# A change to a kernel

A Trainium2 kernel in raw Bass. Each change is traced through the code before it is run; then its result is given, and at the end why.

## The inputs

From the reference program:

~~~python
kernel_name = 'mk_adaln_attn_ffn_d1_seqx_r4_553b1d'
~~~

The reference program's inputs, by name, type and shape:

~~~text
x: float32 [8, 512, 256]
cond_1024: float32 [8, 256]
L0_cond_Wx: float32 [256, 256]
L0_cond_Wh: float32 [256, 256]
L0_cond_b: float32 [256]
L0_attn_A_log: float32 [64]
L0_attn_D: float32 [256]
L0_attn_C_re: float32 [256, 64]
L0_attn_C_im: float32 [256, 64]
L0_attn_log_dt: float32 [256]
L0_cond2_W_f: float32 [256, 256]
L0_cond2_b_f: float32 [256]
L0_cond2_W_i: float32 [256, 256]
L0_cond2_b_i: float32 [256]
L0_cond2_W_h: float32 [256, 256]
L0_cond2_b_h: float32 [256]
L0_ffn_router_w: float32 [256, 16]
L0_ffn_router_b: float32 [16]
L0_ffn_w_gate: float32 [16, 256, 352]
L0_ffn_w_up: float32 [16, 256, 352]
L0_ffn_w_down: float32 [16, 352, 256]
L0_ffn_sw_gate: float32 [256, 352]
L0_ffn_sw_up: float32 [256, 352]
L0_ffn_sw_down: float32 [352, 256]
~~~

## The kernel

This version passes the check below. Parts that the changes do not touch are left out, as marked.

~~~python
from contextlib import ExitStack
import concourse.bass as bass
from concourse import mybir
F32 = mybir.dt.float32
I32 = mybir.dt.int32
BF16 = mybir.dt.bfloat16
F32R = mybir.dt.float32r
ACT = mybir.ActivationFunctionType
ALU = mybir.AluOpType
AX = mybir.AxisListType
P = 128
B, S, D = 8, 512, 256
C = D // P
TB = S // P
R = B * TB
Q = 32
J = P // Q
W = D // J
FILL = 256
G = 8
NST = 64
NH = NST // Q
NG = D // J
CG = 4
NCH = NG // CG
F = 352
FT = [(0, 128), (128, 128), (256, 96)]
NE, K = 16, 2
CAP = int(-(-1.25 * B * S * K // NE))
CT = CAP // P
HALF = CAP // 2
DX = D + 1
XG = 2 * CT * DX
EW = 2 * C * F + 3 * D
N = B * S
NOWHERE = 2 * K * N
PIECES = 8
BACK = 4
EPS = 1e-8
WARM = 8
TURNS = [[(0, t, 6, t) for t in range(4)], [(1, t, 7, t) for t in range(4)], [(c, 4, 6, c) for c in range(2)]]
FIRST = ((0, 2), (1, 3), (4, 5))
EARLY = 2
def build(nc, x_tok, x_steps, h0_rec, h0_gate, wx_d, wh_d, b_rec_d, a_bc_d, a_q_d, dt_bc_d, dt_q_d, c_q_d, d_k_d,
          gate_w, gate_b, router_w, router_b, sh_gate, sh_up, sh_down, ex_gate, ex_up, ex_down,
          ident_d, consts_d, iota_t_d, tri_d, resets_d, iota_e_d, rows_to_d, out, stage):
    k_pad = nc.dram_tensor("k_pad", [D, 2 * P], F32).ap()
    slots_in = nc.dram_tensor("slots_in", [NE * CAP, DX], F32).ap()
    results = nc.dram_tensor("results", [K * N, D], F32).ap()
    with ExitStack() as ctx:
        def sb(name, shape, dt=F32):
            return ctx.enter_context(nc.sbuf_tensor(name, shape, dt))
        def sem(name):
            return ctx.enter_context(nc.semaphore(name))
# ... lines 55 to 70 left out
        rw = sb("rw", [P, C, NE])
        rb = sb("rb", [P, NE])
        ident = sb("ident", [P, P])
        consts = sb("consts", [P, 8])
# ... lines 75 to 86 left out
        big = shared.enter_context(nc.sbuf_tensor("big", [P, R * D], F32))
        uT = big[:, :].rearrange("p (k t b) -> p k t b", k=C, b=B)
        hidT = big[:, :].rearrange("p (c r t) -> p c r t", c=C, t=P)
        tok = shared.enter_context(nc.sbuf_tensor("tok", [P, R * DX], F32))
        u_tok = tok[:, 0:R * D].rearrange("p (g j r) -> p g j r", j=J, r=R)
        hid_tok = tok[:, :].rearrange("p (r d) -> p r d", d=DX)
        mid = shared.enter_context(nc.sbuf_tensor("mid", [P, R * D], F32))
        x1T = mid[:, :].rearrange("p (c r t) -> p c r t", c=C, t=P)
        arena = shared.enter_context(nc.sbuf_tensor("arena", [P, 11776], F32))
        def part(at, shape):
            n = 1
            for s in shape:
                n *= s
            v = arena[:, at:at + n]
            if len(shape) == 2:
                return v.rearrange("p (a b) -> p a b", a=shape[0])
            if len(shape) == 3:
                return v.rearrange("p (a b c) -> p a b c", a=shape[0], b=shape[1])
            if len(shape) == 4:
                return v.rearrange("p (a b c d) -> p a b c d", a=shape[0], b=shape[1], c=shape[2])
            return v
        tp = part(0, [2, CG, J, P + NST])
        qx = part(6144, [2, CG * NH, P])
# ... lines 110 to 121 left out
        lgT = part(8000, [2, 512])
        swg = part(9100, [C, F])
        swu = part(9804, [C, F])
        swd = part(10508, [3, D])
        sact3 = mid[:, 6416:7952].rearrange("p (f t) -> p f t", f=3)
        ssil = part(8000, [2, 512])
# ... lines 128 to 136 left out
        def place(name, shape, dt=F32R):
            return ctx.enter_context(nc.sbuf_tensor(name, shape, dt))
# ... lines 139 to 154 left out
        ps = ctx.enter_context(nc.psum_tensor("ps", [P, 8, 512], F32))
# ... lines 156 to 172 left out
        s_ew = [sem("s_ew0"), sem("s_ew1")]
        s_xg = [sem("s_xg0"), sem("s_xg1")]
        block = ctx.enter_context(nc.Block())
        first = ((wx, wx_d), (tri, tri_d), (brow, b_rec_d), (wh, wh_d), (h0r, h0_rec))
        loads = ((a_q, a_q_d), (dt_q, dt_q_d), (a_bc, a_bc_d),
                 (dt_bc, dt_bc_d), (c_q, c_q_d), (d_k, d_k_d), (consts, consts_d), (iota_t, iota_t_d))
        late = ((ident, ident_d), (h0g, h0_gate), (gw, gate_w), (gb, gate_b), (rw, router_w), (rb, router_b),
                (resets, resets_d), (iota_e, iota_e_d), (rows_to, rows_to_d))
        FIRST_LOADED, LOADED, LATE = 16 * len(first), 16 * len(loads), 16 * len(late)
        def sums_at(group, t):
            return ps[:, 2 * group + t % 2, t // 2 * W:(t // 2 + 1) * W]
        def u_out(engine, copy, half, done):
            for n in range(half, 2 * C * TB, 2):
                tb, k, bq = n // (2 * C), n // 2 % C, n % 2
                engine.wait_ge(s_utr, n + 1)
                for j in range(J):
                    last = copy(u_tok[:, Q * k:Q * k + Q, j, :].rearrange("p g (b t) -> p g b t", t=TB)[:, :, 4 * bq:4 * bq + 4, tb],
                                ps[:, 2 + n % 4, :].rearrange("p (b j g) -> p j g b", b=4, j=J)[:, j])
                last.then_inc(done, 1)
        @block.sync
        def _(sp):
# ... lines 194 to 203 left out
            def ahead(i, z):
                sp.wait_ge(s_xdone, 2 * i + z + 1)
                sp.dma_start(xst[:, z], x_steps[bass.ds(2 * i + 2 + z, 1)].rearrange("o p k t b -> (o p) k t b")).then_inc(s_xs[z], 16)
# ... lines 207 to 224 left out
            def toeplitz(z, chunk):
                for g in range(CG):
                    sp.dma_start(tp[:, z, g, :, 0:P], kt[:, :, bass.ds(chunk * CG + g, 1), :].rearrange("p j o t -> p j (o t)")).then_inc(s_t0[z], 16)
            for z in range(2):
                toeplitz(z, z)
# ... lines 230 to 240 left out
            if stage == 2:
                sp.wait_ge(s_hid, 2 * B)
                sp.dma_start(out.rearrange("p r d -> p (r d)"), big[:]).then_inc(s_out, 16)
                sp.wait_ge(s_out, 16)
                return
            sp.wait_ge(s_x1, NCH)
            sp.dma_start(swg, sh_gate).then_inc(s_sw, 16)
            sp.dma_start(swu, sh_up).then_inc(s_sw, 16)
            sp.dma_start(swd, sh_down).then_inc(s_sw, 16)
            def weights(z, e):
                sp.dma_start(gate_of(ew[:, z]), ex_gate[bass.ds(e, 1)].rearrange("o p c f -> (o p) c f")).then_inc(s_ew[z], 16)
                sp.dma_start(up_of(ew[:, z]), ex_up[bass.ds(e, 1)].rearrange("o p c f -> (o p) c f")).then_inc(s_ew[z], 16)
                sp.dma_start(down_of(ew[:, z]), ex_down[bass.ds(e, 1)].rearrange("o p c f -> (o p) c f")).then_inc(s_ew[z], 16)
            def inputs(z, e):
                sp.dma_start(xg[:, z], slots_in[bass.ds(e * CAP, CAP)].rearrange("(t p) d -> p t d", p=P)).then_inc(s_xg[z], 16)
# ... lines 256 to 279 left out
        def _(pool):
# ... lines 281 to 283 left out
            def decay_args(z, chunk, done):
                d = dta_q[:, bass.ds(CG * chunk, CG), :].rearrange("p g h -> p (g h)")
                pool.tensor_tensor(qx[:, z], d.unsqueeze(2).to_broadcast([P, CG * NH, P]), iota_t[:].unsqueeze(1).to_broadcast([P, CG * NH, P]), ALU.mult).then_inc(done, 1)
            def power_args(z, chunk):
                pool.tensor_tensor(tp[:, z, :, :, P:P + NST].rearrange("p g j n -> p (g j) n"), dt_bc[:, bass.ds(CG * chunk, CG), :].rearrange("p g j -> p (g j)").unsqueeze(2).to_broadcast([P, CG * J, NST]),
                                   a_bc[:].unsqueeze(1).to_broadcast([P, CG * J, NST]), ALU.mult).then_inc(s_pa, 1)
            pool.wait_ge(s_const, LOADED)
            pool.wait_ge(s_dta, 1)
            decay_args(0, 0, s_kq)
            zeros = zero[:, 0:C * G * B].rearrange("p (k t b) -> p k t b", k=C, b=B)
            def keep(i, half):
                group = hring[:, G * half:G * half + G][:, ::-1].rearrange("p t k b -> p k t b")
                pool.wait_ge(s_zero, 1)
                pool.wait_ge(s_h, 4 * G * i + 2 * G * half + 2 * G + 2)
                pool.tensor_tensor(uT[:, :, bass.ds(i * (-2 * G) + (S - G - G * half), G), :], group, zeros, ALU.add).then_inc(s_hist, 1)
            with pool.Fori(0, NCH - 1) as i:
                keep(i, 0)
                pool.wait_ge(s_zero, 1)
                pool.wait_ge(s_kmm, i + 1)
                decay_args(0, i + 1, s_kq)
                keep(i, 1)
            with pool.Fori(NCH - 1, S // G // 2) as i:
                for half in range(2):
                    keep(i, half)
            pool.wait_ge(s_kmm, NCH)
            pool.wait_ge(s_dtm, 4)
            power_args(0, 0)
            power_args(1, 1)
            decay_args(0, 0, s_qa)
            decay_args(1, 1, s_qa)
            def conv_args(s, z):
                pool.wait_ge(s_zero, 1)
                pool.wait_ge(s_tmm, s + 1)
                power_args(z, s + 2)
                pool.wait_ge(s_zero, 1)
                pool.wait_ge(s_qmm, 2 * s + 2)
                decay_args(z, s + 2, s_qa)
            with pool.Fori(0, NCH // 2 - 1) as i:
                for z in range(2):
                    conv_args(2 * i + z, z)
            if stage == 1:
                return
            def gate_products(n, b, z):
# ... lines 327 to 329 left out
                pool.wait_ge(s_r, n + 1)
                pool.tensor_tensor(v(4), v(0), v(2), ALU.mult).then_inc(s_ap, 1)
                if started:
                    pool.wait_ge(s_zero, 1)
                    pool.wait_ge(s_cs, n - 1)
                pool.tensor_tensor(v(5), v(1), v(2), ALU.mult).then_inc(s_ip, 1)
                pool.wait_ge(s_zero, 1)
                pool.wait_ge(s_ip, n + 1)
                pool.wait_ge(s_fic, 3 * n + 3)
                pool.tensor_tensor(v(5), v(5), v(3), ALU.mult).then_inc(s_new, 1)
                if started:
                    hidden_sum(n - 2, b - 1, z)
                if started or n == 1:
                    scaled_new(n - 1, 1 - z)
            def scaled_new(n, z):
                pool.wait_ge(s_zero, 1)
                pool.wait_ge(s_q, n + 1)
                pool.wait_ge(s_new, n + 1)
                pool.tensor_tensor(gbuf[:, z, 5], gbuf[:, z, 5], gbuf[:, z, 7], ALU.mult).then_inc(s_w, 1)
            def hidden_sum(n, b, z):
                pool.wait_ge(s_zero, 1)
                pool.wait_ge(s_cs, n + 1)
                pool.tensor_tensor(hidT[:, z, bass.ds(TB * b, TB), :].rearrange("p r t -> p (r t)"), gbuf[:, z, 7], gbuf[:, z, 6], ALU.add).then_inc(s_hid, 1)
            for z in range(2):
                gate_products(z, 0, z)
# ... lines 355 to 362 left out
            def add_hidden(b):
                for c in range(C):
                    pool.wait_ge(s_hev, 2 * b + c + 1)
                    pool.tensor_tensor(xtok[:, 4 * b:4 * b + 4, c * P:(c + 1) * P], xtok[:, 4 * b:4 * b + 4, c * P:(c + 1) * P],
                                       hid_tok[:, 4 * b:4 * b + 4, c * P:(c + 1) * P], ALU.add).then_inc(s_hadd, 1)
            def early_products(b):
                for f, (f0, fw) in enumerate(FT):
                    pool.wait_ge(s_ssil, 3 * b + f + 1)
                    if b >= 1:
                        pool.wait_ge(s_sdn, b)
                    pool.tensor_tensor(sact3[0:fw, f], early_sil[0:fw, f], early_up[0:fw, f], ALU.mult).then_inc(s_sact, 1)
            early_products(0)
            for b in range(B // 2):
# ... lines 376 to 382 left out
            for k in range(K):
# ... lines 384 to 387 left out
                for r in range(R):
                    pool.indirect_dma_start(out=slots_in[:, :], out_offset=bass.IndirectOffsetOnAxis(ap=idx[:, k, r:r + 1], axis=0),
                                            in_=hid_tok[:, r, :], in_offset=None, bounds_check=NE * CAP - 1, oob_is_err=False).then_inc(s_sc, 16)
            def weights_lo(i, z, wait):
                pool.wait_ge(s_zero, 1)
                pool.wait_ge(s_whi, 2 * i + z + 1)
                if wait:
                    pool.wait_ge(s_edn, 10 * i + 5 * z - 5)
                pool.tensor_tensor(ew_lo[z][:], ew[:, z], ew_hi[:, z].bitcast(F32), ALU.subtract).then_inc(s_wlo, 1)
            def expert(i, z, first, more):
# ... lines 398 to 405 left out
                for t in range(CT):
                    pool.wait_ge(s_eev, 10 * i + 5 * z + t + 1)
                    pool.wait_ge(s_zero, 1)
                    pool.indirect_dma_start(out=results[:, :], out_offset=bass.IndirectOffsetOnAxis(ap=dest[:, z, t:t + 1], axis=0),
                                            in_=yo[:, z, t], in_offset=None, bounds_check=K * N - 1, oob_is_err=False).then_inc(s_yst[z], 16)
            pool.wait_ge(s_yz, 16 * NCH)
            weights_lo(0, 0, False)
# ... lines 413 to 416 left out
        def _(pe):
# ... lines 418 to 420 left out
            def keep_up(columns):
                nc.tensor.matmul(ps[:, 6, 0:columns], zero16[:, 0:P], zero16[:, 0:columns], start=True, stop=True)
            def kernel_sums(piece):
                half, h = piece // NH, piece % NH
                at = slice(half * P // 2, (half + 1) * P // 2)
                for j in range(CG):
                    last = nc.tensor.matmul(ps[Q * j:Q * j + J, 4, at], cblk[:, j, h], qx[:, 0, NH * j + h, at], start=piece == 0, stop=h == NH - 1,
                                            skip_group_check=True, tile_position=(0, Q * j))
                if piece == 2 * NH - 1:
                    last.then_inc(s_kmm, 1)
            def xpart(bank, t):
                for k in range(C):
                    for j in range(J):
                        nc.tensor.matmul(sums_at(bank, t)[Q * j:Q * j + B], xst[:, bank, k, t], wx[:, k, j * W:(j + 1) * W],
                                         start=t < 2 and k == 0, stop=False, skip_group_check=True, tile_position=(0, Q * j))
                for j in range(J):
                    last = nc.tensor.matmul(sums_at(bank, t)[Q * j:Q * j + B], tri[0:1, 1, 0:B], brow[:, j * W:(j + 1) * W],
                                            start=False, stop=False, skip_group_check=True, tile_position=(0, Q * j))
                return last
# ... lines 440 to 446 left out
            def steps(i, bank, more, kernel):
                for t in range(G):
                    n = bank * G + t
                    for k in range(C):
                        pe.wait_ge(s_h, 4 * G * i + 2 * n + k + 1)
                        for j in range(J):
                            last = nc.tensor.matmul(sums_at(bank, t)[Q * j:Q * j + B], hring[:, (n - 1) % (2 * G), k], wh[:, k, j * W:(j + 1) * W],
                                                    start=False, stop=True, skip_group_check=True, tile_position=(0, Q * j))
                    last.then_inc(s_sum, 1)
                    if more:
                        if t == 0:
                            pe.wait_ge(s_xs[1 - bank], 16 * i + 16 + 16 * bank)
                        last = xpart(1 - bank, t)
                        if t == G - 1:
                            last.then_inc(s_xdone, 1)
                    if kernel and 11 <= n < 11 + 2 * NH:
                        if n == 11:
                            pe.wait_ge(s_ps0, 1)
                            pe.wait_ge(s_kqe, i + 1)
                            pe.wait_ge(s_kc, i + 1)
                        kernel_sums(n - 11)
                        continue
                    keep_up(FILL if more else 512)
            IT = S // G // 2
# ... lines 471 to 490 left out
            def own_block(s, z, wait):
                pe.wait_ge(s_ust, s + 1)
                pe.wait_ge(s_pe, s + 1)
                pe.wait_ge(s_t0[z], 8 * CG * (s - z) + 16 * CG)
                for g in range(CG):
                    if wait and g % 2 == 0:
                        pe.wait_ge(s_y, 2 * s - 3 + g // 2)
                    o = (g % 2) * (P + NST)
# ... lines 499 to 505 left out
            def carried(s, z):
                pe.wait_ge(s_ps0, 1)
                pe.wait_ge(s_xc, s + 1)
                pe.wait_ge(s_qe, s + 1)
                for g in range(CG):
                    o = (g % 2) * (P + NST)
# ... lines 512 to 518 left out
            def by_time(s, z, wait):
                pe.wait_ge(s_y, 2 * s + 2)
                if wait:
                    pe.wait_ge(s_x1, s - 1)
                for g in range(CG):
                    last = nc.tensor.transpose(ps[:, 4 + z, g * P:(g + 1) * P], ysb[:, z, g], ident[:])
                last.then_inc(s_ytr, 1)
                keep_up(512)
# ... lines 527 to 543 left out
            if stage == 1:
                return
            def x1_turned(b):
                for c in range(C):
                    if b >= 4:
                        pe.wait_ge(s_hev, 2 * (b - 4) + c + 1)
                    elif b >= 1:
                        pe.wait_ge(s_x1ev, 2 * (b - 1) + c + 1)
                    for tb in range(TB):
                        last = nc.tensor.transpose(ps[:, 6 + c, tb * P:(tb + 1) * P], xtok[:, 4 * b + tb, c * P:(c + 1) * P], ident[:])
                    last.then_inc(s_x1tr, 1)
            def hid_turned(b):
                pe.wait_ge(s_hid, 2 * b + 2)
                for c in range(C):
                    if b + 3 < B:
                        pe.wait_ge(s_x1ev, 2 * (b + 3) + c + 1)
                    else:
                        pe.wait_ge(s_hev, 2 * (b - 1) + c + 1)
                    for tb in range(TB):
                        last = nc.tensor.transpose(ps[:, 6 + c, tb * P:(tb + 1) * P], hidT[:, c, 4 * b + tb, :], ident[:])
                    last.then_inc(s_htr, 1)
            pe.wait_ge(s_x1, NCH)
            x1_turned(0)
            for b in range(B):
                if b + 1 < B:
                    x1_turned(b + 1)
                pe.wait_ge(s_x1ev, 2 * b + 2)
                for z in range(2):
                    if b >= 1:
                        pe.wait_ge(s_fic, 3 * (2 * b + z) - 3)
                    for q in range(3):
                        for c in range(C):
                            last = nc.tensor.matmul(ps[:, 3 * z + q, :], gw[:, q, c, z * P:(z + 1) * P], x1T[:, c, 4 * b:4 * b + 4, :].rearrange("p r t -> p (r t)"), start=c == 0, stop=c == C - 1)
                    last.then_inc(s_gmm, 1)
                if 2 <= b < B - 1:
                    hid_turned(b - 2)
            if stage == 2:
                return
            pe.wait_ge(s_sw, 48)
            def shared_gate_up(b, f, gate, up):
                f0, fw = FT[f]
                for w, bank in ((swg, gate), (swu, up)):
                    for c in range(C):
                        last = nc.tensor.matmul(ps[0:fw, bank, :], w[:, c, f0:f0 + fw], hidT[:, c, 4 * b:4 * b + 4, :].rearrange("p r t -> p (r t)"), start=c == 0, stop=c == C - 1)
                last.then_inc(s_smm, 1)
            def shared_down(b):
                pe.wait_ge(s_sact, 3 * b + 3)
                if b >= 1:
                    pe.wait_ge(s_sacc, b)
                for tb in range(TB):
                    for f, (f0, fw) in enumerate(FT):
                        last = nc.tensor.matmul(ps[:, 4 + tb // 2, (tb % 2) * D:(tb % 2 + 1) * D], sact3[0:fw, f, tb * P:(tb + 1) * P], swd[0:fw, f], start=f == 0, stop=f == 2)
                last.then_inc(s_sdn, 1)
            pe.wait_ge(s_fic, 6 * B - 3)
            shared_gate_up(0, 0, *FIRST[0])
            hid_turned(B - 3)
            pe.wait_ge(s_fic, 6 * B)
            for f in range(1, 3):
                shared_gate_up(0, f, *FIRST[f])
            hid_turned(B - 2)
            hid_turned(B - 1)
            pe.wait_ge(s_hev, 2 * B)
            for b in range(B):
                for c in range(C):
                    last = nc.tensor.matmul(ps[Q * (b % J):Q * (b % J) + NE, 6 + b // J, :].rearrange("p (r t) -> p r t", r=TB), rw[:, c], hidT[:, c, 4 * b:4 * b + 4, :],
                                            start=c == 0, stop=c == C - 1, tile_position=(0, Q * (b % J)))
            last.then_inc(s_lg, 1)
            pe.wait_ge(s_lge, 1)
            for q in range(2):
                for tb in range(TB):
                    last = nc.tensor.transpose(ps[:, 6 + q, tb * P:(tb + 1) * P], lgT[:, q, tb * P:(tb + 1) * P], ident[:])
            last.then_inc(s_ltr, 1)
            def inputs_turned(i, z, units):
                pe.wait_ge(s_xg[z], 16 * i + 16)
                for u in units:
                    if u == 2:
                        pe.wait_ge(s_xev, 6 * i + 3 * z + 1)
                    for c, t, bank, at in TURNS[u]:
                        last = nc.tensor.transpose(ps[:, bank, at * P:(at + 1) * P], xg[:, z, t, c * P:(c + 1) * P], ident[:])
                    last.then_inc(s_xtr, 1)
            def shared_next(b, f):
                nf = 3 * b + f
                if nf - 2 < 3 * EARLY:
                    pe.wait_ge(s_ssil, nf - 1)
                else:
                    pe.wait_ge(s_sact, nf - 1)
                shared_gate_up(b, f, nf % 2, 2 + nf % 2)
            for b in range(B):
                if b >= 1:
                    shared_next(b, 1)
                    shared_next(b, 2)
                if b == 1:
                    pe.wait_ge(s_cnt, 1)
                    for h in range(2):
                        last = nc.tensor.matmul(ps[:, 6 + h, :], tri[:, h], rt[:, 9], start=True, stop=True)
                    last.then_inc(s_rank, 1)
                if b + 1 < B:
                    shared_next(b + 1, 0)
                if b == 0:
                    pe.wait_ge(s_ssil, 3)
                if b == B - 1:
                    inputs_turned(0, 0, (0, 1))
                shared_down(b)
            def expert(i, z, first, more):
                pe.wait_ge(s_xev, 6 * i + 3 * z + 3)
                pe.wait_ge(s_wlo, 2 * i + z + 1)
                for m in range(6):
                    hf, f = m // 3, m % 3
                    f0, fw = FT[f]
# ... lines 653 to 662 left out
                for t in range(CT):
                    pe.wait_ge(s_elo, 12 * i + 6 * z + (3 if (t + 1) * P <= HALF else 6))
                    if not (first and t < 2):
                        pe.wait_ge(s_eev, 10 * i + 5 * z + t - 1)
# ... lines 667 to 681 left out
        def _(act):
            act.preload_act_table(ACT.Tanh)
            act.wait_ge(s_const, LOADED)
            nc.scalar.activation(a_bc[:], a_bc[:], ACT.Exp).then_inc(s_dtm, 1)
            nc.scalar.activation(a_q[:], a_q[:], ACT.Exp).then_inc(s_dtm, 1)
            nc.scalar.activation(dt_bc[:], dt_bc[:], ACT.Exp).then_inc(s_dtm, 1)
            nc.scalar.activation(dt_q[:], dt_q[:], ACT.Exp).then_inc(s_dtm, 1)
            act.wait_ge(s_dta, 1)
            nc.scalar.activation(lam[:], dta_q[:], ACT.Exp, scale=-float(P)).then_inc(s_lam, 1)
            def steps(i, kernel):
                for n in range(2 * G):
                    if n % G == 0:
                        act.wait_ge(s_hist, 2 * i + n // G + 1)
                    for k in range(C):
                        act.wait_ge(s_zt, 4 * G * i + 2 * n + k + 1)
                        nc.scalar.activation(hring[:, n, k], zt[:, n % 2, k * Q:k * Q + B], ACT.Tanh).then_inc(s_h, 1)
                    if kernel and 2 <= n < 2 + CG * NH:
                        if n == 2:
                            act.wait_ge(s_kq, i + 1)
                        last = nc.scalar.activation(qx[:, 0, n - 2], qx[:, 0, n - 2], ACT.Exp, scale=-1.0)
                        if n == 1 + CG * NH:
                            last.then_inc(s_kqe, 1)
            with act.Fori(0, NCH) as i:
                steps(i, True)
            with act.Fori(NCH, S // G // 2) as i:
                steps(i, False)
            u_out(act, lambda to, v: nc.scalar.activation(to, v, ACT.Copy), 1, s_uea)
            def powers(s, z):
                act.wait_ge(s_pa, s + 1)
                nc.scalar.activation(tp[:, z, :, :, P:P + NST], tp[:, z, :, :, P:P + NST], ACT.Exp, scale=consts[:, 4:5]).then_inc(s_pe, 1)
            def decays(s, z):
                act.wait_ge(s_qa, s + 1)
                nc.scalar.activation(qx[:, z], qx[:, z], ACT.Exp, scale=-1.0).then_inc(s_qe, 1)
            def sums_out(s, z, hb, wait):
                if wait and hb == 0:
                    act.wait_ge(s_ytr, s - 1)
                act.wait_ge(s_qmm, 2 * s + hb + 1)
                nc.scalar.activation(ysb[:, z, 2 * hb:2 * hb + 2], ps[:, 2 * z + hb, 0:2 * (P + NST)].rearrange("p (g t) -> p g t", g=2)[:, :, 0:P], ACT.Copy).then_inc(s_y, 1)
            for z in range(2):
                powers(z, z)
                decays(z, z)
            for s in range(2):
                sums_out(s, s, 0, False)
                powers(s + 2, s)
                sums_out(s, s, 1, False)
                decays(s + 2, s)
            with act.Fori(1, NCH // 2 - 1) as i:
                for z in range(2):
                    sums_out(2 * i + z, z, 0, True)
                    powers(2 * i + z + 2, z)
# ... lines 732 to 739 left out
            def x1_out(b):
                for c in range(C):
                    act.wait_ge(s_zero, 1)
                    act.wait_ge(s_x1tr, 2 * b + c + 1)
                    nc.scalar.activation(x1T[:, c, bass.ds(TB * b, TB), :], ps[:, 6 + c, :].rearrange("p (r t) -> p r t", r=TB), ACT.Copy).then_inc(s_x1ev, 1)
            def gates(n, z, wait):
                act.wait_ge(s_gmm, n + 1)
                if wait:
                    act.wait_ge(s_new, n - 1)
                for q, function in enumerate((ACT.Sigmoid, ACT.Sigmoid, ACT.Identity)):
                    nc.scalar.activation(gbuf[:, z, q if q < 2 else 3], ps[:, 3 * z + q, :], function, bias=gb[:, q, z:z + 1]).then_inc(s_fic, 1)
            def hid_out(b):
                for c in range(C):
                    act.wait_ge(s_zero, 1)
                    act.wait_ge(s_htr, 2 * b + c + 1)
                    nc.scalar.activation(hid_tok[:, bass.ds(TB * b, TB), c * P:(c + 1) * P], ps[:, 6 + c, :].rearrange("p (r d) -> p r d", r=TB), ACT.Copy).then_inc(s_hev, 1)
            x1_out(0)
            x1_out(1)
            for z in range(2):
                gates(z, z, False)
            x1_out(2)
            for z in range(2):
                gates(2 + z, z, True)
            with act.Fori(2, B - 1) as b:
                x1_out(b + 1)
                for z in range(2):
                    gates(2 * b + z, z, True)
                hid_out(b - 2)
            for z in range(2):
                gates(2 * B - 2 + z, z, True)
            hid_out(B - 3)
            if stage == 2:
                return
            def shared_silu(nf):
                fw = FT[nf % 3][1]
                act.wait_ge(s_smm, nf + 1)
                if nf >= 3 * EARLY:
                    act.wait_ge(s_sact, nf - 1)
                    nc.scalar.activation(ssil[0:fw, nf % 2], ps[0:fw, nf % 2, :], ACT.Silu).then_inc(s_ssil, 1)
                    return
                if nf >= 3:
                    act.wait_ge(s_sact, nf - 2)
                gate, up = FIRST[nf] if nf < 3 else (nf % 2, 2 + nf % 2)
                nc.scalar.activation(early_sil[0:fw, nf % 3], ps[0:fw, gate, :], ACT.Silu)
                nc.scalar.activation(early_up[0:fw, nf % 3], ps[0:fw, up, :], ACT.Copy).then_inc(s_ssil, 1)
            for nf in range(3):
                shared_silu(nf)
            hid_out(B - 2)
            hid_out(B - 1)
            act.wait_ge(s_lg, 1)
            act.wait_ge(s_hid, 2 * B)
            nc.scalar.activation(lgT, ps[:, 6:8, :], ACT.Copy).then_inc(s_lge, 1)
            act.wait_ge(s_z, 1)
            nc.scalar.activation(rt[:, 1], rt[:, 1], ACT.Exp).then_inc(s_e, 1)
            act.preload_act_table(ACT.Silu)
            def weights_hi(i, z, parts):
                if 0 in parts:
                    act.wait_ge(s_ew[z], 48 * i + 48)
                for p in parts:
                    at = (gate_of, up_of, down_of)[p]
                    last = nc.scalar.activation(at(ew_hi[:, z]), at(ew[:, z]), ACT.Copy)
                if 2 in parts:
                    last.then_inc(s_whi, 1)
            def inputs_hi(i, z, units):
                for u in units:
                    act.wait_ge(s_xtr, 6 * i + 3 * z + u + 1)
                    c, t, bank, at = TURNS[u][0]
                    n = len(TURNS[u])
                    if u < 2:
                        ins = nc.scalar.activation(xgT_hi[:, u, 0:n * P], ps[:, bank, 0:n * P], ACT.Copy)
                    else:
                        ins = nc.scalar.activation(xgT_hi[:, :, t * P:(t + 1) * P], ps[:, bank, at * P:(at + n) * P].rearrange("p (c t) -> p c t", c=C), ACT.Copy)
                    ins.then_inc(s_xhi, 1)
            def expert(i, z, first, more):
                def product_hi(m):
                    hf, f = m // 3, m % 3
                    fw = FT[f][1]
                    act.wait_ge(s_eact, 12 * i + 6 * z + m + 1)
                    nc.scalar.activation(eact_hi[0:fw, f, hf * HALF:(hf + 1) * HALF], eprod[0:fw, m % 2], ACT.Copy).then_inc(s_ehi, 1)
                def results_out(t):
                    act.wait_ge(s_edn, 10 * i + 5 * z + t + 1)
                    if t == 0 and not isinstance(i, int) or t == 0 and i > 0:
                        act.wait_ge(s_yst[z], 16 * CT * i)
                    nc.scalar.activation(yo[:, z, t], ps[:, 4 + (z + t) % 2, 0:D], ACT.Copy).then_inc(s_eev, 1)
                for m in range(6):
                    fw = FT[m % 3][1]
                    act.wait_ge(s_emm, 12 * i + 6 * z + m + 1)
                    if not (first and m < 2):
                        act.wait_ge(s_eact, 12 * i + 6 * z + m - 1)
                    nc.scalar.activation(esil[0:fw, m % 2], ps[0:fw, m % 2, 0:HALF], ACT.Silu).then_inc(s_esil, 1)
                    if m >= 1:
                        product_hi(m - 1)
                    if more and 1 <= m <= 3:
                        weights_hi(i + z, 1 - z, (m - 1,))
                product_hi(5)
                if more:
                    inputs_hi(i + z, 1 - z, (0, 1))
                for t in range(CT):
                    results_out(t)
                    if more and t == 2:
                        inputs_hi(i + z, 1 - z, (2,))
            for nf in range(3, 3 * B):
                if nf == 3 * B - 2:
                    act.wait_ge(s_sc, 16 * R * K)
                    weights_hi(0, 0, (0, 1, 2))
                shared_silu(nf)
            inputs_hi(0, 0, (0, 1, 2))
            for z in range(2):
                expert(0, z, z == 0, True)
            with act.Fori(1, NE // 2 - 1) as i:
                for z in range(2):
# ... lines 851 to 854 left out
        def _(dve):
            chain = [0]
            def link(ins):
                ins.then_inc(s_c, 1)
                chain[0] = chain[0] + 1
                dve.wait_ge(s_c, chain[0])
# ... lines 861 to 865 left out
            dve.wait_ge(s_dtm, 4)
            nc.vector.tensor_tensor(dta_q[:], dt_q[:].unsqueeze(2).to_broadcast([P, NG, NH]), a_q[:].unsqueeze(1).to_broadcast([P, NG, NH]), ALU.mult).then_inc(s_dta, 1)
            def kernel_states(i):
                c = c_q[:, bass.ds(CG * i, CG), :].rearrange("p g h -> p (g h)")
                nc.vector.tensor_tensor(cblk.rearrange("p g h j -> p (g h) j"), c.unsqueeze(2).to_broadcast([P, CG * NH, J]), consts[:, 0:J].unsqueeze(1).to_broadcast([P, CG * NH, J]), ALU.mult).then_inc(s_kc, 1)
            def kernel_out(i):
                dve.wait_ge(s_kmm, i + 1)
                dve.wait_ge(s_kst, 16 * CG * i + 16)
                nc.vector.tensor_scalar(ksb[:, 1:P], ps[:, 4, 1:P], 1.0, None, ALU.mult)
                nc.vector.tensor_tensor(ksb[:, 0:1], ps[:, 4, 0:1], d_k[:, bass.ds(i, 1)], ALU.add).then_inc(s_kev, 1)
            IT = S // G // 2
            def turn(i, n):
                dve.wait_ge(s_sum, 2 * G * i + n + 1)
                bank, t = n // G, n % G
                for k in range(C):
                    nc.vector.transpose(zt[:, n % 2, k * Q:(k + 1) * Q], sums_at(bank, t)[:, k * Q:(k + 1) * Q]).then_inc(s_zt, 1)
            def steps(i, kernel):
                for n in range(2 * G):
                    turn(i, n)
                    if kernel and n == 4:
                        kernel_states(i)
                    if kernel and n == 15:
                        kernel_out(i)
# ... lines 889 to 893 left out
            def states(z, chunk):
                nc.vector.tensor_scalar(ust[:, z].rearrange("p g j r -> p (g j r)"), u_tok[:, bass.ds(CG * chunk, CG)].rearrange("p g j r -> p (g j r)"), 1.0, None, ALU.mult).then_inc(s_ust, 1)
            def carry(chunk, z):
                dve.wait_ge(s_tmm, chunk + 1)
# ... lines 898 to 906 left out
                cv = c_q[:, bass.ds(CG * chunk, CG), :].rearrange("p g h -> p (g h)").unsqueeze(2).unsqueeze(3).to_broadcast([P, CG * NH, B, TB - 1])
                nc.vector.tensor_tensor(xc[:, z].rearrange("p n (b t) -> p n b t", t=TB)[:, :, :, 1:TB], sv[:, :, :, 0:TB - 1], cv, ALU.mult).then_inc(s_xc, 1)
            def add_x(chunk, z):
                dve.wait_ge(s_ytr, chunk + 1)
                for j in range(J):
                    xv = xtok[:, :, bass.ds(NG * j + CG * chunk, CG)].rearrange("p r g -> p g r")
                    last = nc.vector.tensor_tensor(xv, ps[:, 4 + z, :].rearrange("p (g j r) -> p j g r", g=CG, j=J)[:, j], xv, ALU.add)
                last.then_inc(s_x1, 1)
# ... lines 915 to 917 left out
            PER = 5
# ... lines 919 to 940 left out
            def sums(n, z):
                dve.wait_ge(s_w, n + 1)
                nc.vector.tensor_tensor_scan(gbuf[:, z, 7], gbuf[:, z, 5], zeros, 0.0, ALU.add, ALU.add).then_inc(s_cs, 1)
            def divide(n, z):
                v = lambda m: gbuf[:, z, m]
                dve.wait_ge(s_fic, 3 * n + 2)
                link(nc.vector.scalar_tensor_tensor(v(2), v(0), EPS, v(1), ALU.add, ALU.add))
                nc.vector.reciprocal(v(2), v(2)).then_inc(s_r, 1)
            def products(n, b, z):
                v = lambda m: gbuf[:, z, m]
                dve.wait_ge(s_ap, n + 1)
                link(nc.vector.tensor_scalar(v(4), v(4), EPS, None, ALU.add))
                nc.vector.tensor_tensor_scan(v(7)[:, ::-1], v(4)[:, ::-1], zeros, 1.0, ALU.mult, ALU.add).then_inc(s_q, 1)
                nc.vector.tensor_tensor_scan(v(6), v(4), zeros, h0g[:, z, bass.ds(b, 1)], ALU.mult, ALU.add)
            base = chain[0]
# ... lines 956 to 971 left out
            def shared_sum(b):
                dve.wait_ge(s_sdn, b + 1)
                dve.wait_ge(s_hadd, 2 * b + 2)
                for q in range(2):
                    last = nc.vector.tensor_tensor(xtok[:, 4 * b + 2 * q:4 * b + 2 * q + 2, :], ps[:, 4 + q, :].rearrange("p (r d) -> p r d", r=2), xtok[:, 4 * b + 2 * q:4 * b + 2 * q + 2, :], ALU.add)
                last.then_inc(s_sacc, 1)
            v = lambda m: rt[:, m].rearrange("p (r e) -> p r e", e=NE)
            row = lambda m: sm[:, m]
            wide = lambda m: sm[:, m].unsqueeze(2).to_broadcast([P, R, NE])
            each = lambda a: a.unsqueeze(1).to_broadcast([P, R, NE])
            dve.wait_ge(s_ltr, 1)
            for q in range(2):
                for tb in range(TB):
                    last = nc.vector.tensor_tensor(v(0).rearrange("p (b t) e -> p b t e", t=TB)[:, J * q:J * q + J, tb], ps[:, 6 + q, tb * P:(tb + 1) * P].rearrange("p (j e) -> p j e", j=J)[:, :, 0:NE],
                                                   rb[:].unsqueeze(1).to_broadcast([P, J, NE]), ALU.add)
            link(last)
            link(nc.vector.tensor_reduce(row(0), v(0), AX.X, ALU.max))
            nc.vector.tensor_tensor(v(1), v(0), wide(0), ALU.subtract).then_inc(s_z, 1)
            dve.wait_ge(s_e, 1)
            link(nc.vector.tensor_reduce(row(1), v(1), AX.X, ALU.add))
            link(nc.vector.reciprocal(row(2), row(1)))
            link(nc.vector.tensor_tensor(v(2), v(1), wide(2), ALU.mult))
            for k in range(K):
# ... lines 995 to 1022 left out
                link(nc.vector.tensor_tensor(row(15), row(14), row(13), ALU.add))
                last = nc.vector.tensor_copy(idx[:, k], row(15))
            last.then_inc(s_idx, 1)
            for b in range(1, B):
                if b >= EARLY:
                    for f, (f0, fw) in enumerate(FT):
                        nf = 3 * b + f
                        dve.wait_ge(s_ssil, nf + 1)
                        dve.wait_ge(s_sdn, b)
                        nc.vector.tensor_tensor(sact3[0:fw, f], ssil[0:fw, nf % 2], ps[0:fw, 2 + nf % 2, :], ALU.mult).then_inc(s_sact, 1)
                if b < B - 1:
                    shared_sum(b)
            def inputs_lo(i, z):
                for u, tiles in enumerate(TURNS):
                    dve.wait_ge(s_xhi, 6 * i + 3 * z + u + 1)
                    c, t, bank, at = tiles[0]
                    n = len(tiles)
                    if u < 2:
                        ins = nc.vector.tensor_tensor(xgT_lo[:, u, 0:n * P], ps[:, bank, 0:n * P], xgT_hi[:, u, 0:n * P].bitcast(F32), ALU.subtract)
                    else:
                        ins = nc.vector.tensor_tensor(xgT_lo[:, :, t * P:(t + 1) * P], ps[:, bank, at * P:(at + n) * P].rearrange("p (c t) -> p c t", c=C),
                                                      xgT_hi[:, :, t * P:(t + 1) * P].bitcast(F32), ALU.subtract)
                    ins.then_inc(s_xev, 1)
            def expert(i, z, first, more):
                def product_lo(m):
                    hf, f = m // 3, m % 3
                    fw = FT[f][1]
                    dve.wait_ge(s_ehi, 12 * i + 6 * z + m + 1)
                    at = slice(hf * HALF, (hf + 1) * HALF)
                    nc.vector.tensor_tensor(eact_lo[0:fw, f, at], eprod[0:fw, m % 2], eact_hi[0:fw, f, at].bitcast(F32), ALU.subtract).then_inc(s_elo, 1)
                for m in range(6):
                    fw = FT[m % 3][1]
                    dve.wait_ge(s_esil, 12 * i + 6 * z + m + 1)
                    if not (first and m < 2):
                        dve.wait_ge(s_elo, 12 * i + 6 * z + m - 1)
                    nc.vector.tensor_tensor(eprod[0:fw, m % 2], esil[0:fw, m % 2], ps[0:fw, 2 + m % 2, 0:HALF], ALU.mult).then_inc(s_eact, 1)
                    if m >= 1:
                        product_lo(m - 1)
# ... lines 1061 to 1072 left out
            for g in range(R // BACK):
                dve.wait_ge(s_back[g], 16 * K)
                for k in range(K):
                    for r in range(BACK * g, BACK * g + BACK):
                        if k >= 1:
                            dve.wait_ge(s_comb, K * BACK * g + (k - 1) * BACK + r % BACK + 1)
                        nc.vector.scalar_tensor_tensor(xtok[:, r], back[k][:, r], wt[:, k, r:r + 1], xtok[:, r], ALU.mult, ALU.add).then_inc(s_comb, 1)
STAGE = 0
def kernel(x, cond_1024, L0_cond_Wx, L0_cond_Wh, L0_cond_b, L0_attn_A_log, L0_attn_D, L0_attn_C_re, L0_attn_C_im,
# ... lines 1082 to 1088 left out
    def rows(w):
        return np.asarray(w).reshape(C, P, -1).transpose(1, 0, 2)
    def rec(w):
        return np.asarray(w).reshape(J, C, Q, -1).transpose(0, 2, 1, 3).reshape(P, C, -1)
    def down(w):
        w = np.asarray(w)
        w = np.concatenate([w, np.zeros((3 * P - F, D), f32)])
        return w.reshape(3, P, D).transpose(1, 0, 2)
# ... lines 1097 to 1101 left out
    consts = np.zeros((P, 8), f32)
# ... lines 1103 to 1108 left out
    arrays = {
# ... lines 1110 to 1117 left out
        "a_q": np.tile(a_log.reshape(NH, Q).T, (J, 1)),
# ... lines 1119 to 1142 left out
    args = [nc.dram_tensor(n, a.shape, mybir.dt.from_np(a.dtype), kind="ExternalInput").ap() for n, a in arrays.items()]
    out = nc.dram_tensor("out", [P, R, D], F32, kind="ExternalOutput").ap()
# ... lines 1145 to 1150 left out
~~~

## The check

Each version is built for the chip and then run in the instruction-level simulator with its race detector on. The run must end, and the outputs must be finite and agree with the reference within bounds. A version can fail by a data race, a semaphore race, a deadlock, NaN or inf, wrong values, a read of memory that it has not written, or a refusal by the build. The simulator fills memory that was never written with NaN and refuses most reads of bytes that still belong to an earlier tile.

## Change 1, to the kernel above

~~~diff
--- before.py
+++ after.py
@@ -39,7 +39,6 @@
 EPS = 1e-8
 WARM = 8
 TURNS = [[(0, t, 6, t) for t in range(4)], [(1, t, 7, t) for t in range(4)], [(c, 4, 6, c) for c in range(2)]]
-FIRST = ((0, 2), (1, 3), (4, 5))
 EARLY = 2
 def build(nc, x_tok, x_steps, h0_rec, h0_gate, wx_d, wh_d, b_rec_d, a_bc_d, a_q_d, dt_bc_d, dt_q_d, c_q_d, d_k_d,
           gate_w, gate_b, router_w, router_b, sh_gate, sh_up, sh_down, ex_gate, ex_up, ex_down,
@@ -179,6 +178,9 @@
         late = ((ident, ident_d), (h0g, h0_gate), (gw, gate_w), (gb, gate_b), (rw, router_w), (rb, router_b),
                 (resets, resets_d), (iota_e, iota_e_d), (rows_to, rows_to_d))
         FIRST_LOADED, LOADED, LATE = 16 * len(first), 16 * len(loads), 16 * len(late)
+        def shared_banks(nf):
+            pair = nf if nf < 2 else (nf + 1) % 2
+            return pair, 2 + pair
         def sums_at(group, t):
             return ps[:, 2 * group + t % 2, t // 2 * W:(t // 2 + 1) * W]
         def u_out(engine, copy, half, done):
@@ -565,10 +567,12 @@
             pe.wait_ge(s_x1, NCH)
             x1_turned(0)
             for b in range(B):
-                if b + 1 < B:
+                if 1 <= b < B - 1:
                     x1_turned(b + 1)
                 pe.wait_ge(s_x1ev, 2 * b + 2)
                 for z in range(2):
+                    if b == 0 and z == 1:
+                        x1_turned(1)
                     if b >= 1:
                         pe.wait_ge(s_fic, 3 * (2 * b + z) - 3)
                     for q in range(3):
@@ -580,9 +584,9 @@
             if stage == 2:
                 return
             pe.wait_ge(s_sw, 48)
-            def shared_gate_up(b, f, gate, up):
+            def shared_gate_up(b, f):
                 f0, fw = FT[f]
-                for w, bank in ((swg, gate), (swu, up)):
+                for w, bank in zip((swg, swu), shared_banks(3 * b + f)):
                     for c in range(C):
                         last = nc.tensor.matmul(ps[0:fw, bank, :], w[:, c, f0:f0 + fw], hidT[:, c, 4 * b:4 * b + 4, :].rearrange("p r t -> p (r t)"), start=c == 0, stop=c == C - 1)
                 last.then_inc(s_smm, 1)
@@ -595,24 +599,31 @@
                         last = nc.tensor.matmul(ps[:, 4 + tb // 2, (tb % 2) * D:(tb % 2 + 1) * D], sact3[0:fw, f, tb * P:(tb + 1) * P], swd[0:fw, f], start=f == 0, stop=f == 2)
                 last.then_inc(s_sdn, 1)
             pe.wait_ge(s_fic, 6 * B - 3)
-            shared_gate_up(0, 0, *FIRST[0])
+            shared_gate_up(0, 0)
             hid_turned(B - 3)
             pe.wait_ge(s_fic, 6 * B)
-            for f in range(1, 3):
-                shared_gate_up(0, f, *FIRST[f])
+            shared_gate_up(0, 1)
+            def logits(b):
+                for c in range(C):
+                    last = nc.tensor.matmul(ps[Q * (b % J):Q * (b % J) + NE, 4 + b // J, :].rearrange("p (r t) -> p r t", r=TB), rw[:, c], hidT[:, c, 4 * b:4 * b + 4, :],
+                                            start=c == 0, stop=c == C - 1, tile_position=(0, Q * (b % J)))
+                return last
+            for b in range(B - 2):
+                logits(b)
             hid_turned(B - 2)
-            hid_turned(B - 1)
-            pe.wait_ge(s_hev, 2 * B)
-            for b in range(B):
-                for c in range(C):
-                    last = nc.tensor.matmul(ps[Q * (b % J):Q * (b % J) + NE, 6 + b // J, :].rearrange("p (r t) -> p r t", r=TB), rw[:, c], hidT[:, c, 4 * b:4 * b + 4, :],
-                                            start=c == 0, stop=c == C - 1, tile_position=(0, Q * (b % J)))
+            pe.wait_ge(s_hid, 2 * B)
+            for b in range(B - 2, B):
+                last = logits(b)
             last.then_inc(s_lg, 1)
             pe.wait_ge(s_lge, 1)
+            pe.wait_ge(s_ssil, 1)
             for q in range(2):
                 for tb in range(TB):
-                    last = nc.tensor.transpose(ps[:, 6 + q, tb * P:(tb + 1) * P], lgT[:, q, tb * P:(tb + 1) * P], ident[:])
+                    last = nc.tensor.transpose(ps[:, 2 * q, tb * P:(tb + 1) * P], lgT[:, q, tb * P:(tb + 1) * P], ident[:])
             last.then_inc(s_ltr, 1)
+            hid_turned(B - 1)
+            pe.wait_ge(s_ssil, 2)
+            shared_gate_up(0, 2)
             def inputs_turned(i, z, units):
                 pe.wait_ge(s_xg[z], 16 * i + 16)
                 for u in units:
@@ -623,24 +634,25 @@
                     last.then_inc(s_xtr, 1)
             def shared_next(b, f):
                 nf = 3 * b + f
-                if nf - 2 < 3 * EARLY:
+                if nf == 3:
+                    pe.wait_ge(s_z, 1)
+                elif nf - 2 < 3 * EARLY:
                     pe.wait_ge(s_ssil, nf - 1)
                 else:
                     pe.wait_ge(s_sact, nf - 1)
-                shared_gate_up(b, f, nf % 2, 2 + nf % 2)
+                shared_gate_up(b, f)
             for b in range(B):
                 if b >= 1:
                     shared_next(b, 1)
                     shared_next(b, 2)
                 if b == 1:
                     pe.wait_ge(s_cnt, 1)
+                    pe.wait_ge(s_hev, 2 * B)
                     for h in range(2):
                         last = nc.tensor.matmul(ps[:, 6 + h, :], tri[:, h], rt[:, 9], start=True, stop=True)
                     last.then_inc(s_rank, 1)
                 if b + 1 < B:
                     shared_next(b + 1, 0)
-                if b == 0:
-                    pe.wait_ge(s_ssil, 3)
                 if b == B - 1:
                     inputs_turned(0, 0, (0, 1))
                 shared_down(b)
@@ -688,7 +700,7 @@
             nc.scalar.activation(dt_q[:], dt_q[:], ACT.Exp).then_inc(s_dtm, 1)
             act.wait_ge(s_dta, 1)
             nc.scalar.activation(lam[:], dta_q[:], ACT.Exp, scale=-float(P)).then_inc(s_lam, 1)
-            def steps(i, kernel):
+            def steps(i, kernel, conv=False):
                 for n in range(2 * G):
                     if n % G == 0:
                         act.wait_ge(s_hist, 2 * i + n // G + 1)
@@ -701,10 +713,24 @@
                         last = nc.scalar.activation(qx[:, 0, n - 2], qx[:, 0, n - 2], ACT.Exp, scale=-1.0)
                         if n == 1 + CG * NH:
                             last.then_inc(s_kqe, 1)
+                    if conv:
+                        first_args(n)
             with act.Fori(0, NCH) as i:
                 steps(i, True)
-            with act.Fori(NCH, S // G // 2) as i:
+            def first_args(n):
+                z, decay, g = n // (2 * CG), n // CG % 2, n % CG
+                if n == 0:
+                    act.wait_ge(s_pa, 2)
+                    act.wait_ge(s_qa, 2)
+                if decay:
+                    last = nc.scalar.activation(qx[:, z, NH * g:NH * g + NH], qx[:, z, NH * g:NH * g + NH], ACT.Exp, scale=-1.0)
+                else:
+                    last = nc.scalar.activation(tp[:, z, g, :, P:P + NST], tp[:, z, g, :, P:P + NST], ACT.Exp, scale=consts[:, 4:5])
+                if g == CG - 1:
+                    last.then_inc(s_qe if decay else s_pe, 1)
+            with act.Fori(NCH, S // G // 2 - 1) as i:
                 steps(i, False)
+            steps(S // G // 2 - 1, False, True)
             u_out(act, lambda to, v: nc.scalar.activation(to, v, ACT.Copy), 1, s_uea)
             def powers(s, z):
                 act.wait_ge(s_pa, s + 1)
@@ -717,9 +743,6 @@
                     act.wait_ge(s_ytr, s - 1)
                 act.wait_ge(s_qmm, 2 * s + hb + 1)
                 nc.scalar.activation(ysb[:, z, 2 * hb:2 * hb + 2], ps[:, 2 * z + hb, 0:2 * (P + NST)].rearrange("p (g t) -> p g t", g=2)[:, :, 0:P], ACT.Copy).then_inc(s_y, 1)
-            for z in range(2):
-                powers(z, z)
-                decays(z, z)
             for s in range(2):
                 sums_out(s, s, 0, False)
                 powers(s + 2, s)
@@ -754,9 +777,9 @@
                     act.wait_ge(s_htr, 2 * b + c + 1)
                     nc.scalar.activation(hid_tok[:, bass.ds(TB * b, TB), c * P:(c + 1) * P], ps[:, 6 + c, :].rearrange("p (r d) -> p r d", r=TB), ACT.Copy).then_inc(s_hev, 1)
             x1_out(0)
+            gates(0, 0, False)
             x1_out(1)
-            for z in range(2):
-                gates(z, z, False)
+            gates(1, 1, False)
             x1_out(2)
             for z in range(2):
                 gates(2 + z, z, True)
@@ -773,22 +796,22 @@
             def shared_silu(nf):
                 fw = FT[nf % 3][1]
                 act.wait_ge(s_smm, nf + 1)
+                gate, up = shared_banks(nf)
                 if nf >= 3 * EARLY:
                     act.wait_ge(s_sact, nf - 1)
-                    nc.scalar.activation(ssil[0:fw, nf % 2], ps[0:fw, nf % 2, :], ACT.Silu).then_inc(s_ssil, 1)
+                    nc.scalar.activation(ssil[0:fw, nf % 2], ps[0:fw, gate, :], ACT.Silu).then_inc(s_ssil, 1)
                     return
                 if nf >= 3:
                     act.wait_ge(s_sact, nf - 2)
-                gate, up = FIRST[nf] if nf < 3 else (nf % 2, 2 + nf % 2)
                 nc.scalar.activation(early_sil[0:fw, nf % 3], ps[0:fw, gate, :], ACT.Silu)
                 nc.scalar.activation(early_up[0:fw, nf % 3], ps[0:fw, up, :], ACT.Copy).then_inc(s_ssil, 1)
-            for nf in range(3):
+            for nf in range(2):
                 shared_silu(nf)
             hid_out(B - 2)
-            hid_out(B - 1)
             act.wait_ge(s_lg, 1)
             act.wait_ge(s_hid, 2 * B)
-            nc.scalar.activation(lgT, ps[:, 6:8, :], ACT.Copy).then_inc(s_lge, 1)
+            nc.scalar.activation(lgT, ps[:, 4:6, :], ACT.Copy).then_inc(s_lge, 1)
+            hid_out(B - 1)
             act.wait_ge(s_z, 1)
             nc.scalar.activation(rt[:, 1], rt[:, 1], ACT.Exp).then_inc(s_e, 1)
             act.preload_act_table(ACT.Silu)
@@ -838,7 +861,7 @@
                     results_out(t)
                     if more and t == 2:
                         inputs_hi(i + z, 1 - z, (2,))
-            for nf in range(3, 3 * B):
+            for nf in range(2, 3 * B):
                 if nf == 3 * B - 2:
                     act.wait_ge(s_sc, 16 * R * K)
                     weights_hi(0, 0, (0, 1, 2))
@@ -982,7 +1005,7 @@
             dve.wait_ge(s_ltr, 1)
             for q in range(2):
                 for tb in range(TB):
-                    last = nc.vector.tensor_tensor(v(0).rearrange("p (b t) e -> p b t e", t=TB)[:, J * q:J * q + J, tb], ps[:, 6 + q, tb * P:(tb + 1) * P].rearrange("p (j e) -> p j e", j=J)[:, :, 0:NE],
+                    last = nc.vector.tensor_tensor(v(0).rearrange("p (b t) e -> p b t e", t=TB)[:, J * q:J * q + J, tb], ps[:, 2 * q, tb * P:(tb + 1) * P].rearrange("p (j e) -> p j e", j=J)[:, :, 0:NE],
                                                    rb[:].unsqueeze(1).to_broadcast([P, J, NE]), ALU.add)
             link(last)
             link(nc.vector.tensor_reduce(row(0), v(0), AX.X, ALU.max))
@@ -1029,7 +1052,7 @@
                         nf = 3 * b + f
                         dve.wait_ge(s_ssil, nf + 1)
                         dve.wait_ge(s_sdn, b)
-                        nc.vector.tensor_tensor(sact3[0:fw, f], ssil[0:fw, nf % 2], ps[0:fw, 2 + nf % 2, :], ALU.mult).then_inc(s_sact, 1)
+                        nc.vector.tensor_tensor(sact3[0:fw, f], ssil[0:fw, nf % 2], ps[0:fw, shared_banks(nf)[1], :], ALU.mult).then_inc(s_sact, 1)
                 if b < B - 1:
                     shared_sum(b)
             def inputs_lo(i, z):
~~~

### Trace

1. The hunks in order.
 - `FIRST` is removed and `shared_banks(nf)` added. It gives nf 0 → banks (0,2), 1 → (1,3), 2 → (1,3), 3 → (0,2), 4 → (1,3), alternating after that.
 - PE gate loop: `x1_turned(1)` moves between z=0 and z=1 of b=0 (banks 6, 7).
 - PE `shared_gate_up` takes its banks from `shared_banks`.
 - PE logits move to banks 4, 5, and their transposes to banks 0, 2. `hid_turned(7)` and `shared_gate_up(0, 2)` move after them, with waits on `s_hid`, `s_ssil`.
 - PE `shared_next` waits on `s_z` at nf=3. `s_hev` is waited before the rank matmuls. The `s_ssil` 3 wait at b=0 is removed.
 - ACT: `steps` gets `conv`; `first_args(n)` runs the first powers and decays (`tp`, `qx`, `s_pa`, `s_qa`, `s_pe`, `s_qe`) inside the last recurrence trip. The old `powers(z, z)`, `decays(z, z)` block goes.
 - ACT: `gates(0)` goes before `x1_out(1)`; `shared_silu(2)` goes after Exp; `lgT` reads banks 4:6; `hid_out(7)` goes after it.
 - DVE reads logits from banks 2q and the up product from `shared_banks(nf)[1]`.

2. `x1_turned` move. PE at b=0 waits `s_x1ev` 2, runs the z=0 matmuls (`s_gmm` 1), then turns tile 1, which waits `s_x1ev` 1 and 2, already met. ACT runs `x1_out(0)`, then `gates(0)` on `s_gmm` 1, then `x1_out(1)` on `s_x1tr` 3 and 4. PE at b=1 turns tile 2 on `s_x1ev` 3 and 4, and its z=0 waits `s_fic` 3, given by `gates(0)`. At b=6 the guard `1 <= b < B - 1` turns tile 7; b=7 turns none. Each of the eight tiles is turned once, and the two engines' orders match.

3. Banks 0 to 3 in the shared part. Is a bank overwritten before its reader is done?
 - nf=0: `s_fic` 45 covers n=14, banks 0..2. nf=1: `s_fic` 48.
 - Transposes into 0 and 2: `pe.wait_ge(s_ssil, 1)` means `shared_silu(0)` has read both.
 - nf=2 on (1,3): `s_ssil` 2 covers nf=1.
 - nf=3 on (0,2): `s_z` 1 comes from a DVE instruction issued after `link(last)` on the logit reads.
 - nf=4 needs nf=2 read: `s_ssil` 3. nf=5 waits `s_ssil` 4, nf=6 waits 5, nf=7 waits 6, nf=8 waits `s_sact` 7, meaning the nf=6 product is done.
 - Last: nf=23 on (0,2) waits `s_sact` 22, and nf=21 was its previous user.
 The waits by nf fit the new map.

4. Logits in banks 4, 5. The last gate reader of these banks is n=15, closed by `pe.wait_ge(s_fic, 6 * B)`. Logits 0..5 read `hidT` after `hid_turned(5)` waited `s_hid` 12; 6 and 7 follow `s_hid` 16. Each pair of matmuls fills 16 of 32 partitions of its quadrant. The other 16 keep finite gate sums, which DVE drops with `[:, :, 0:NE]`. `shared_down(0)` next writes banks 4 and 5, after PE waited `s_lge`, so the removed `s_ssil` 3 wait, which guarded nf=2's former banks (4,5), is no longer needed there.

5. Order around Exp. ACT: silu 0, silu 1, `hid_out(6)`, `s_lg`, copy (`s_lge`), `hid_out(7)`, `s_z`, Exp, silu 2. PE: logits 0..5, `hid_turned(6)` on `s_hev` 11 and 12, logits 6 and 7, `s_lge`, transposes, `hid_turned(7)` on `s_hev` 13 and 14, nf=2. The `s_z` instruction of DVE needs only `s_ltr` after the gate work. Pool's `early_products(0)` waits `s_ssil` 3 later than before, but `s_hid` 16 precedes it. The rank matmuls into 6, 7 wait `s_hev` 16. No cycle shows in this part.

6. `first_args`. ACT now runs `Fori(NCH, S // G // 2 - 1)`, that is i=16..30, and then `steps(31, False, True)`. For n=0..15 the map z = n//8, decay = n//4 % 2, g = n % 4 gives powers z0, decays z0, powers z1, decays z1. The slices `qx[:, z, NH*g:NH*g+NH]` and `tp[:, z, g, :, P:P+NST]` cover what the old calls covered, and each group of four increments once. The operands are SBUF reads and writes on ScalarE, as before.

7. When do the waits of `first_args` clear? At n=0 it does `act.wait_ge(s_pa, 2)` and `act.wait_ge(s_qa, 2)`, after step 0's two Tanh and before step 1's. The second increments come from `power_args(1, 1)` and `decay_args(1, 1, s_qa)` on Pool. Pool's code is not touched by the diff, and its order is:
 - `with pool.Fori(NCH - 1, S // G // 2) as i:` with `keep(i, half)` for i=15..31,
 - then `pool.wait_ge(s_kmm, NCH)`, `s_dtm`, then `power_args(0, 0)` and the rest.
 So `keep(31, 0)` and `keep(31, 1)` come before any `power_args`.

8. What does `keep(31, 0)` need? `pool.wait_ge(s_h, 4 * G * i + 2 * G * half + 2 * G + 2)` with G=8: 992 + 0 + 16 + 2 = 1010. ACT adds two to `s_h` per step. PE's first step waits 1 and 2 before any Tanh, so two increments stand for the initial state. After ACT's step n of trip i the count is 2 + 32i + 2(n + 1). At i=31, n=0 that is 2 + 992 + 2 = 996. The value 1010 is reached after n=7, and `keep(31, 1)` needs 1026, after n=15.

9. Can the ACT queue pass the wait? The waits stand on ACT's own stream ahead of steps 1..15, and the Trainium skill describes the ScalarE queue as strict FIFO and each engine as having its own instruction stream. ACT cannot issue step 1's Tanh past the unmet `s_pa`.
 Could an unseen line raise `s_pa` earlier? The old `powers(s, z)` waited `s_pa` s + 1 with `power_args(0, 0)` as its first producer; an increment ahead of it would have let ACT read unfilled `tp`, so the printed producers are the count.

10. Does ACT reach n=0 of i=31? `s_hist` must be 63 there. At i=0 ACT already needs 1 and 2 before the matching keeps, so two starting increments are given in left-out lines; 63 then means `keep(30, 0)` done, which holds in the passing code's order. Pool can finish trip 30, since 2 + 992 = 994 after ACT's trip 30 is exactly its need, 960 + 16 + 16 + 2. So ACT stops at `s_pa` 2 holding `s_h` at 996, Pool stops at `s_h` 1010, and PE and DVE starve behind ACT.

11. Weighing. The recurrence up to trip 30 is unchanged, so nothing earlier can fail. The bank remapping and the reordered gates and logits close, but they lie after the stall. The cycle between ACT (waits `s_pa`, `s_qa`) and Pool (waits `s_h`) is met on every schedule. The forecast is a deadlock in the last recurrence trip.

Verdict before the run: it deadlocks (chance of passing: 3 in 100).

### Result

The version deadlocked.

~~~text
DeadlockException: Deadlock detected!
simulate(): machine quiescent with 42 timeline(s) still parked — deadlock:
  core 0 I-2557: parked on SemWait { wait: SyncWait { sync_type: semaphore, id: 115, ant_name: Some("s_h"), wait_mode: sem_ge_imm, wait_value: Some(997), wait_reg: None }, receive_overhead_ns: 29 }
  core 0 I-5155: parked on SemWait { wait: SyncWait { sync_type: semaphore, id: 122, ant_name: Some("s_pa"), wait_mode: sem_ge_imm, wait_value: Some(2), wait_reg: None }, receive_overhead_ns: 4 }
  core 0 I-6100: parked on SemWait { wait: SyncWait { sync_type: semaphore, id: 113, ant_name: Some("s_sum"), wait_mode: sem_ge_reg, wait_value: None, wait_reg: Some("DVE_tmp_6097") }, receive_overhead_ns: 7 }
[cut]
~~~

## Trying a fix

Step 7 found it, with steps 8 to 10: ACT parks at `s_pa` 2. `s_h` stops at 996, so the 997 wait is PE's step 2 of trip 31. Pool's line is cut. The first `power_args` and `decay_args` must precede `keep(31, 0)`; after `s_kmm` 16 `qx` is free.

~~~diff
--- before.py
+++ after.py
@@ -305,5 +305,5 @@
                 decay_args(0, i + 1, s_kq)
                 keep(i, 1)
-            with pool.Fori(NCH - 1, S // G // 2) as i:
+            with pool.Fori(NCH - 1, NCH + 1) as i:
                 for half in range(2):
                     keep(i, half)
@@ -314,4 +314,7 @@
             decay_args(0, 0, s_qa)
             decay_args(1, 1, s_qa)
+            with pool.Fori(NCH + 1, S // G // 2) as i:
+                for half in range(2):
+                    keep(i, half)
             def conv_args(s, z):
                 pool.wait_ge(s_zero, 1)
~~~

Pool now gives `s_pa` 2 and `s_qa` 2 after `keep(16, 1)`, needing only `s_kmm` 16, which PE raises in trip 15, and `s_dtm` 4. The keeps stay in order, so `s_hist` counts alike. The new risk is that `tp` and `qx` are filled during trips 17 to 31: a left-out tile over the same part of `arena` would race. The printed uses show none, and the later bank changes appear to close. Chance of passing: 86 in 100.

The patched version passed the check.

The run confirms that the cycle is gone and that the bank and gate hunks pass along with it, though no run tested those hunks alone; the patched version was not run on a chip. The patch cures the fault and keeps the whole change. `keep(16, 1)` itself waits `s_h` 546, which ACT reaches at the end of trip 16. Pool's later keeps now queue behind four products. By the printed waits, placing the products between `keep(30, 1)` and `keep(31, 0)` would also break the cycle (not run).

## Why change 1 failed

The deciding rule is in the code: the producer stood behind a wait that needs the consumer's later Tanh, so no schedule could meet both waits. The original kernel was protected because its `powers(z, z)` and `decays(z, z)` stood after the whole recurrence.

A chip would likely hang too (not run): the Trainium skill's page on debugging hangs names unsatisfiable semaphore waits as a cause.

The trace in hindsight. Steps 7 to 10 decided the case, and they hold. Steps 8 and 10 inferred two starting increments of `s_h` and of `s_hist` in left-out lines. The printed PE wait and the parked 997 support the former. The printed waits force only one for `s_hist`, since `keep(0, 0)` could give the second; with one, 63 would mean `keep(30, 1)`, which Pool also reaches, so the stall is the same. Step 9 likewise reasoned that no unseen line raises `s_pa`, and ACT's parked wait bears this out.

The bank and gate findings of steps 2 to 5 lie after the stall, so the failing run does not test them. The patched version keeps those edits and passed.

To carry over. When a consumer's wait is moved earlier in its engine's order, find its producer in the other engine's instruction order and check that no wait ahead of that producer needs, directly or through other engines, something the consumer's engine issues after its new wait.
